# A change to a kernel

A Trainium2 kernel in raw Bass. Each change is traced through the code before it is run; then its result is given, and at the end why.

## The kernel

This version passes the check below. Parts that the changes do not touch are left out, as marked.

~~~python
import concourse.bass as bass
from concourse import mybir
from contextlib import ExitStack
import math
import numpy as np
P = 128
NS, NV, MU = 64, 96, 32
ROW = NS + NV
ROWA = ROW + 1
NW = 2 * NS + 2 * MU
OUTW = ROWA + MU
G = 4
SPARE = 8
EPS = 1e-5
NEIGHBORS = 16.0
UNROLL = 4
class Step:
    def __init__(self, i, c):
        self.i, self.c = i, c
        self.n = c if i is None else i * UNROLL + c
    def __add__(self, d):
        return Step(self.i, self.c + d)
    def slot(self, slots=2):
        return self.c % slots
    def round(self, slots=2):
        return self.c // slots if self.i is None else self.i * (UNROLL // slots) + self.c // slots
    def within(self, count):
        return self.i is not None or 0 <= self.c < count
def wait(eng, sem, count):
    if not isinstance(count, int) or count > 0:
        eng.wait_ge(sem, count)
def software_pipeline(eng, first, last, fill, drain, step):
    count = max(drain - fill + 1, 0) // UNROLL
    for k in range(first, fill):
        step(Step(None, k))
    if count:
        with eng.Fori(0, count, 1) as i:
            for u in range(UNROLL):
                step(Step(i, fill + u))
    for k in range(fill + UNROLL * count, last + 1):
        step(Step(None, k))
def gnn_program(nc, xa, src, dst, dst_rows, ea4, ea8t, fc_w1, fc_w2, lin1_s, lin1_v, lin2_a, lin2_b,
                sc_s, sc_v, ident, later, acc, out):
    fp32, i32 = mybir.dt.float32, mybir.dt.int32
    ALU, ACT = mybir.AluOpType, mybir.ActivationFunctionType
    NT = dst.shape[1]
    NPAIR = NT // 2
    NG = NT // G
    NODES = NT * P
# ... lines 50 to 52 left out
    with ExitStack() as ctx:
        def sb(name, shape, dt=fp32):
            return ctx.enter_context(nc.sbuf_tensor(name, shape, dt))
        def ps(name):
            return ctx.enter_context(nc.psum_tensor(name, [P, 512], fp32))
        def sem(name):
            return ctx.enter_context(nc.semaphore(name))
        ident_sb = sb("ident_sb", [P, P])
        later_sb = sb("later_sb", [P, 2 * P])
        fc_w1_sb = sb("fc_w1_sb", [8, NS])
        fc_w2_sb = sb("fc_w2_sb", [P, NW])
        lin1_s_sb = sb("lin1_s_sb", [P, NS])
        lin1_v_sb = sb("lin1_v_sb", [NV, NV])
        lin2_a_sb = sb("lin2_a_sb", [P, NS + 1 + MU])
        lin2_b_sb = sb("lin2_b_sb", [P, OUTW])
        sc_s_sb = sb("sc_s_sb", [P, NS])
        sc_v_sb = sb("sc_v_sb", [NV, NV])
        half_pi = sb("half_pi", [P, 1])
        minus_half = sb("minus_half", [P, G])
        dst_i = sb("dst_i", [P, NT], i32)
        dst_f = sb("dst_f", [P, NT])
        spare_row = sb("spare_row", [P, NT], i32)
        to_spare = sb("to_spare", [P, NT])
        ea4_sb = sb("ea4_sb", [P, NT, 4])
        zeros = sb("zeros", [P, SPARE * ROWA])
        src_sb = sb("src_sb", [P, UNROLL, 2], i32)
        x_sb = sb("x_sb", [P, UNROLL, 2, ROWA])
# ... lines 80 to 90 left out
        vq_sb = sb("vq_sb", [P, 2, MU, 3])
        feat_sb = sb("feat_sb", [P, UNROLL, 2, OUTW])
        same_sb = sb("same_sb", [P, 2, 3, P])
        junk_sb = sb("junk_sb", [P, 3, P])
        later_cnt = sb("later_cnt", [P, 2, 2])
        shift_sb = sb("shift_sb", [P, 2, 2])
        row_sb = sb("row_sb", [P, UNROLL, 2], i32)
        comb_sb = sb("comb_sb", [P, UNROLL, 2, ROWA])
        xn_sb = sb("xn_sb", [P, UNROLL, G, ROWA])
        cs_sb = sb("cs_sb", [P, UNROLL, G, ROWA])
        xnt_sb = sb("xnt_sb", [P, 2, 2, 4 * P])
        y_sb = sb("y_sb", [P, UNROLL, G, ROW])
        ang = sb("ang", [P, 2, G])
        turns = sb("turns", [P, 2, G])
        red = sb("red", [P, 2, G])
        redabs = sb("redabs", [P, 2, G])
        trig = sb("trig", [P, 2, 2, G])
# ... lines 108 to 111 left out
        rstd = sb("rstd", [P, UNROLL, G])
        minus_mean = sb("minus_mean", [P, G])
        shift = sb("shift", [P, UNROLL, G])
        XT, Z, F, PT, OUT, COMB = (ps(n) for n in ("XT", "Z", "F", "PT", "OUT", "COMB"))
        W = ctx.enter_context(nc.psum_tensor("W", [P, 2, 512], fp32))
        xnt_banks = ((XT, PT), (F, Z))
        sc_banks = ((W[:, 0, :], W[:, 1, :]), (OUT, COMB))
        consts = sem("consts")
        idx_in = sem("idx_in")
        zeroed_tile = sem("zeroed_tile")
        acc_zeroed = sem("acc_zeroed")
        prep = sem("prep")
        weights_scaled = sem("weights_scaled")
        gathered = [sem(f"gathered{s}") for s in range(UNROLL)]
        src_in = [sem(f"src_in{s}") for s in range(UNROLL)]
        e8_in = [sem(f"e8_in{s}") for s in range(UNROLL)]
        dstrow_in = [sem(f"dstrow_in{s}") for s in range(UNROLL)]
        scattered = [sem(f"scattered{j}") for j in range(2)]
        xt_ready, z_ready, f_ready, w_ready = sem("xt_ready"), sem("z_ready"), sem("f_ready"), sem("w_ready")
        prodt_ready, out_ready, comb_ready = sem("prodt_ready"), sem("out_ready"), sem("comb_ready")
        h_done, xt_copied, f_copied, pt_copied = sem("h_done"), sem("xt_copied"), sem("f_copied"), sem("pt_copied")
        out_copied, comb_copied = sem("out_copied"), sem("comb_copied")
        q_done, prod_done, feat_done = sem("q_done"), sem("prod_done"), sem("feat_done")
        same_done, row_done = sem("same_done"), sem("row_done")
        tm_done, ts_done, vq_done, cnt_done, spare_done = (sem(n) for n in ("tm_done", "ts_done", "vq_done", "cnt_done", "spare_done"))
        xn_in = [sem(f"xn_in{s}") for s in range(UNROLL)]
        acc_in = [sem(f"acc_in{s}") for s in range(UNROLL)]
        stored = [sem(f"stored{s}") for s in range(UNROLL)]
        xnt_ready, xnt_copied, sc_ready = sem("xnt_ready"), sem("xnt_copied"), sem("sc_ready")
        red_done, abs_done, trig_done = sem("red_done"), sem("abs_done"), sem("trig_done")
        mv_done, eps_done, rstd_done, norm_done = (sem(n) for n in ("mv_done", "eps_done", "rstd_done", "norm_done"))
        pool_passed, dve_passed, sp_passed = sem("pool_passed"), sem("dve_passed"), sem("sp_passed")
        ang_chain = sem("ang_chain")
        y_chain = sem("y_chain")
        stat_chain = sem("stat_chain")
        triga_done = sem("triga_done")
        shift_done = sem("shift_done")
        block = ctx.enter_context(nc.Block())
        N_CONSTS = 10
        @block.sync
        def _(sp):
            for to, frm in ((ident_sb, ident), (later_sb, later), (fc_w1_sb, fc_w1), (fc_w2_sb, fc_w2),
                            (lin1_s_sb, lin1_s), (lin1_v_sb, lin1_v), (lin2_a_sb, lin2_a),
                            (lin2_b_sb, lin2_b), (sc_s_sb, sc_s), (sc_v_sb, sc_v)):
                sp.dma_start(to[:, :], frm).then_inc(consts, 16)
            sp.wait_ge(zeroed_tile, 1)
            reps = acc.shape[0] // (SPARE * P)
            sp.dma_start(acc.rearrange("(p r k) c -> p r (k c)", p=P, k=SPARE),
                         zeros[:, :].rearrange("p (r c) -> p r c", r=1).to_broadcast([P, reps, SPARE * ROWA])
                         ).then_inc(acc_zeroed, 16)
            def load(k):
                wait(sp, gathered[k.slot(UNROLL)], k.round(UNROLL) * 32)
                sp.sem_inc(sp_passed, 1)
                sp.dma_start(src_sb[:, k.slot(UNROLL), :], src[k.n, :, :]).then_inc(src_in[k.slot(UNROLL)], 16)
                wait(sp, z_ready, (k + (1 - UNROLL)).n)
                sp.sem_inc(sp_passed, 1)
                sp.dma_start(e8_sb[:, k.slot(UNROLL), :], ea8t[k.n, :, :]).then_inc(e8_in[k.slot(UNROLL)], 16)
                wait(sp, same_done, (k + (1 - UNROLL)).n)
                sp.sem_inc(sp_passed, 1)
                sp.dma_start(dstrow_sb[:, k.slot(UNROLL), :, :],
                             dst_rows[k.n, :, :].rearrange("(o j) e -> o j e", o=1).to_broadcast([P, 2, P])
                             ).then_inc(dstrow_in[k.slot(UNROLL)], 16)
            software_pipeline(sp, 0, NPAIR - 1, UNROLL, NPAIR - 1, load)
            def load_nodes(g, first=False):
                wait(sp, y_chain, (g + (1 - UNROLL)).n * (2 * G))
                sp.sem_inc(sp_passed, 1)
                sp.dma_start(xn_sb[:, g.slot(UNROLL), :, :], xa_g[g.n, :, :]).then_inc(xn_in[g.slot(UNROLL)], 16)
                if first:
                    sp.wait_ge(scattered[0], 16 * NPAIR)
                    sp.wait_ge(scattered[1], 16 * NPAIR)
                sp.dma_start(cs_sb[:, g.slot(UNROLL), :, :], acc_g[g.n, :, :]).then_inc(acc_in[g.slot(UNROLL)], 16)
            load_nodes(Step(None, 0), first=True)
            software_pipeline(sp, 1, NG - 1, UNROLL, NG - 1, load_nodes)
        @block.gpsimd
        def _(pool):
            pool.memset(zeros[:, :], 0.0).then_inc(zeroed_tile, 1)
            pool.memset(half_pi[:, :], math.pi / 2).then_inc(prep, 1)
            pool.memset(minus_half[:, :], -0.5).then_inc(prep, 1)
            pool.iota(spare_row[:, :], pattern=[[0, NPAIR], [P, 2]], base=NODES, channel_multiplier=1).then_inc(prep, 1)
            def step(k):
                s = k + -4
                if s.within(NPAIR):
                    if s.i is None and s.c == 0:
                        pool.wait_ge(acc_zeroed, 16)
                    pool.wait_ge(comb_copied, (s + 1).n)
                    pool.wait_ge(row_done, (s + 1).n)
                    for j in range(2):
                        wait(pool, scattered[j], s.n * 16)
                    pool.sem_inc(pool_passed, 1)
                    for j in range(2):
                        pool.indirect_dma_start(
                            out=acc, out_offset=bass.IndirectOffsetOnAxis(ap=row_sb[:, s.slot(UNROLL), j:j + 1], axis=0),
                            in_=comb_sb[:, s.slot(UNROLL), j, :], in_offset=None, compute_op=ALU.add,
                        ).then_inc(scattered[j], 16)
                g = k + 3
                if g.within(NPAIR):
                    wait(pool, xt_ready, (g + (1 - UNROLL)).n)
                    wait(pool, q_done, (g + (1 - UNROLL)).n)
                    wait(pool, src_in[g.slot(UNROLL)], (g.round(UNROLL) + 1) * 16)
                    pool.sem_inc(pool_passed, 1)
                    for j in range(2):
                        pool.indirect_dma_start(
                            out=x_sb[:, g.slot(UNROLL), j, :], out_offset=None, in_=xa,
                            in_offset=bass.IndirectOffsetOnAxis(ap=src_sb[:, g.slot(UNROLL), j:j + 1], axis=0),
                        ).then_inc(gathered[g.slot(UNROLL)], 16)
            software_pipeline(pool, -3, NPAIR + 3, 4, NPAIR - 4, step)
            def node_step(k):
                pool.wait_ge(mv_done, (k + 1).n)
                wait(pool, shift_done, k.n)
                wait(pool, norm_done, (k + (1 - UNROLL)).n)
                pool.sem_inc(pool_passed, 1)
                s = k.slot(UNROLL)
                pool.tensor_scalar(vareps[:, :], meanvar[:, s, :, 1], EPS, None, ALU.add).then_inc(eps_done, 1)
                pool.tensor_scalar(minus_mean[:, :], meanvar[:, s, :, 0], -1.0, None, ALU.mult)
                pool.wait_ge(eps_done, (k + 1).n)
                pool.tensor_tensor(out=rstd[:, s, :], in0=vareps[:, :], in1=minus_half[:, :],
                                   op=ALU.pow).then_inc(rstd_done, 1)
                pool.wait_ge(rstd_done, (k + 1).n)
                pool.tensor_tensor(out=shift[:, s, :], in0=minus_mean[:, :], in1=rstd[:, s, :],
                                   op=ALU.mult).then_inc(shift_done, 1)
            software_pipeline(pool, 0, NG - 1, UNROLL, NG - 1, node_step)
        @block.tensor
        def _(pe):
            pe.wait_ge(consts, 16 * N_CONSTS)
            pe.wait_ge(weights_scaled, 1)
            def step(k):
                e = k + -4
                if e.within(NPAIR):
                    pe.wait_ge(feat_done, (e + 1).n)
                    pe.wait_ge(same_done, (e + 1).n)
                    wait(pe, comb_copied, e.n)
                    for j, b, f, start in ((0, 0, 0, True), (1, 1, 0, True), (1, 2, 1, False)):
                        last = nc.tensor.matmul(COMB[:, j * ROWA:(j + 1) * ROWA], same_sb[:, e.slot(), b, :],
                                                feat_sb[:, e.slot(UNROLL), f, 0:ROWA], start=start, stop=j == 0 or not start)
                    last.then_inc(comb_ready, 1)
                d = k + -2
                if d.within(NPAIR):
                    pe.wait_ge(pt_copied, (d + 1).n)
                    wait(pe, out_copied, d.n)
                    for j in range(2):
                        o = j * OUTW
                        nc.tensor.matmul(OUT[:, o:o + OUTW], pt_sb[:, d.slot(), (2 + j) * P:(3 + j) * P],
                                         lin2_b_sb[:, :], start=True, stop=False)
                        last = nc.tensor.matmul(OUT[:, o + NV:o + OUTW], pt_sb[:, d.slot(), j * P:(j + 1) * P],
                                                lin2_a_sb[:, :], start=False, stop=True)
                    last.then_inc(out_ready, 1)
                c = k + -1
                if c.within(NPAIR):
                    pe.wait_ge(prod_done, (c + 1).n)
                    wait(pe, pt_copied, c.n)
                    for j in range(2):
                        nc.tensor.transpose(PT[:, j * P:(j + 1) * P], pa_sb[:, c.slot(), j, :], ident_sb[:, :])
                    for j in range(2):
                        last = nc.tensor.transpose(PT[:, (2 + j) * P:(3 + j) * P], pb_sb[:, c.slot(), j, :], ident_sb[:, :])
                    last.then_inc(prodt_ready, 1)
                if k.within(NPAIR):
                    pe.wait_ge(xt_copied, (k + 1).n)
                    wait(pe, f_copied, k.n)
                    for j in range(2):
                        nc.tensor.matmul(F[:, j * ROW:j * ROW + NS], xt_sb[NS:P, k.slot(), (2 + j) * P:(3 + j) * P],
                                         lin1_s_sb[NS:P, :], start=True, stop=True)
                        last = nc.tensor.matmul(F[:, j * ROW + NS:(j + 1) * ROW],
                                                xt_sb[0:NV, k.slot(), j * P:(j + 1) * P],
                                                lin1_v_sb[:, :], start=True, stop=True)
                    last.then_inc(f_ready, 1)
                    pe.wait_ge(h_done, (k + 1).n)
                    wait(pe, prod_done, k.n)
                    for j in range(2):
                        last = nc.tensor.matmul(W[:, j, 0:NW], h_sb[j * NS:(j + 1) * NS, k.slot(), :],
                                                fc_w2_sb[j * NS:(j + 1) * NS, :], start=True, stop=True)
                    last.then_inc(w_ready, 1)
                a = k + 1
                if a.within(NPAIR):
                    wait(pe, e8_in[a.slot(UNROLL)], (a.round(UNROLL) + 1) * 16)
                    wait(pe, h_done, a.n)
                    for j in range(2):
                        last = nc.tensor.matmul(Z[j * NS:(j + 1) * NS, 0:P], fc_w1_sb[:, :],
                                                e8_sb[:, a.slot(UNROLL), j * P:(j + 1) * P], start=True, stop=True)
                    last.then_inc(z_ready, 1)
                    wait(pe, gathered[a.slot(UNROLL)], (a.round(UNROLL) + 1) * 32)
                    wait(pe, xt_copied, a.n)
                    for j in range(2):
                        nc.tensor.transpose(XT[:, j * P:(j + 1) * P], x_sb[:, a.slot(UNROLL), j, 0:P], ident_sb[:, :])
                        last = nc.tensor.transpose(XT[:, (2 + j) * P:(3 + j) * P], x_sb[:, a.slot(UNROLL), j, ROW - P:ROW], ident_sb[:, :])
                    last.then_inc(xt_ready, 1)
            software_pipeline(pe, -1, NPAIR + 3, 4, NPAIR - 2, step)
            pe.wait_ge(xt_copied, NPAIR)
            pe.wait_ge(pt_copied, NPAIR)
            pe.wait_ge(prod_done, NPAIR)
            pe.wait_ge(comb_copied, NPAIR)
            def node_step(k):
                if k.within(NG):
                    pe.wait_ge(xnt_copied, (k + 1).n)
                    wait(pe, y_chain, (k + -1).n * (2 * G))
                    for j in range(G):
                        bank = sc_banks[k.slot()][j // 2]
                        o = j % 2 * ROW
                        nc.tensor.matmul(bank[:, o:o + NV], xnt_sb[0:NV, k.slot(), j // 2, (j % 2) * P:(1 + j % 2) * P],
                                         sc_v_sb[:, :], start=True, stop=True)
                        last = nc.tensor.matmul(bank[:, o + NV:o + ROW], xnt_sb[NS:P, k.slot(), j // 2, (2 + j % 2) * P:(3 + j % 2) * P],
                                                sc_s_sb[NS:P, :], start=True, stop=True)
                    last.then_inc(sc_ready, 1)
                a = k + 1
                if a.within(NG):
                    wait(pe, xn_in[a.slot(UNROLL)], (a.round(UNROLL) + 1) * 16)
                    wait(pe, xnt_copied, (a + -1).n)
                    for b in range(2):
                        bank = xnt_banks[a.slot()][b]
                        for j in range(2):
                            nc.tensor.transpose(bank[:, j * P:(j + 1) * P], xn_sb[:, a.slot(UNROLL), 2 * b + j, 0:P], ident_sb[:, :])
                            last = nc.tensor.transpose(bank[:, (2 + j) * P:(3 + j) * P],
                                                       xn_sb[:, a.slot(UNROLL), 2 * b + j, ROW - P:ROW], ident_sb[:, :])
                    last.then_inc(xnt_ready, 1)
            software_pipeline(pe, -1, NG - 1, 1, NG - 2, node_step)
        @block.scalar
        def _(act):
            act.dma_start(dst_i[:, :], dst).then_inc(idx_in, 16)
            act.dma_start(ea4_sb[:, :, :], ea4).then_inc(idx_in, 16)
            def step(k):
                e = k + -4
                if e.within(NPAIR):
                    act.wait_ge(comb_ready, (e + 1).n)
                    for j in range(2):
                        wait(act, scattered[j], (e + (1 - UNROLL)).n * 16)
                    nc.scalar.copy(comb_sb[:, e.slot(UNROLL), :, :], COMB[:, 0:2 * ROWA].rearrange("p (j c) -> p j c", j=2)
                                   ).then_inc(comb_copied, 1)
                d = k + -2
                if d.within(NPAIR):
                    act.wait_ge(out_ready, (d + 1).n)
                    wait(act, comb_ready, (d + (1 - UNROLL)).n)
                    nc.scalar.copy(feat_sb[:, d.slot(UNROLL), :, :], OUT[:, 0:2 * OUTW].rearrange("p (j c) -> p j c", j=2)
                                   ).then_inc(out_copied, 1)
                c = k + -1
                if c.within(NPAIR):
                    act.wait_ge(prodt_ready, (c + 1).n)
                    wait(act, out_ready, (c + -1).n)
                    nc.scalar.copy(pt_sb[:, c.slot(), :], PT[:, :]).then_inc(pt_copied, 1)
                if k.within(NPAIR):
                    act.wait_ge(f_ready, (k + 1).n)
                    wait(act, prod_done, (k + -1).n)
                    nc.scalar.copy(f_sb[:, k.slot(), :, :], F[:, 0:2 * ROW].rearrange("p (j c) -> p j c", j=2)
                                   ).then_inc(f_copied, 1)
                a = k + 1
                if a.within(NPAIR):
                    act.wait_ge(z_ready, (a + 1).n)
                    wait(act, w_ready, (a + -1).n)
                    nc.scalar.activation(h_sb[:, a.slot(), :], Z[:, 0:P], ACT.Silu, scale=1.0 / math.sqrt(8.0)
                                         ).then_inc(h_done, 1)
                    act.wait_ge(xt_ready, (a + 1).n)
                    nc.scalar.copy(xt_sb[:, a.slot(), :], XT[:, :]).then_inc(xt_copied, 1)
            software_pipeline(act, -1, NPAIR + 3, 7, NPAIR - 2, step)
            act.wait_ge(prep, 3)
            def node_step(k):
                a = k + 1
                if a.within(NG):
                    act.wait_ge(red_done, (a + 1).n)
                    wait(act, triga_done, (a + -1).n)
                    nc.scalar.activation(redabs[:, a.slot(), :], red[:, a.slot(), :], ACT.Abs).then_inc(abs_done, 1)
                    nc.scalar.activation(trig[:, a.slot(), 1, :], red[:, a.slot(), :], ACT.Sin)
                    act.wait_ge(abs_done, (a + 1).n)
                    nc.scalar.activation(trig[:, a.slot(), 0, :], redabs[:, a.slot(), :], ACT.Sin,
                                         bias=half_pi[:, :], scale=-1.0).then_inc(trig_done, 1)
                    act.wait_ge(xnt_ready, (a + 1).n)
                    wait(act, sc_ready, (a + -1).n)
                    for b in range(2):
                        last = nc.scalar.copy(xnt_sb[:, a.slot(), b, :], xnt_banks[a.slot()][b][:, :])
                    last.then_inc(xnt_copied, 1)
                s = k + -2
                if s.within(NG):
                    act.wait_ge(shift_done, (s + 1).n)
                    t = s.slot(UNROLL)
                    for j in range(G):
                        last = nc.scalar.activation(y_sb[:, t, j, :], y_sb[:, t, j, :], ACT.Identity,
                                                    bias=shift[:, t, j:j + 1], scale=rstd[:, t, j:j + 1])
                    last.then_inc(norm_done, 1)
                    act.wait_ge(norm_done, (s + 1).n)
                    act.dma_start(out_g[s.n, :, :], y_sb[:, t, :, :]).then_inc(stored[t], 16)
            software_pipeline(act, -1, NG + 1, 2, NG - 2, node_step)
            for s in range(UNROLL):
                act.wait_ge(stored[s], 16 * len(range(s, NG, UNROLL)))
        @block.vector
        def _(dve):
            dve.wait_ge(consts, 16 * N_CONSTS)
            s64, s32 = 1.0 / math.sqrt(NS), 1.0 / math.sqrt(MU)
            s96 = 1.0 / math.sqrt(NS + MU) / math.sqrt(NEIGHBORS)
            for w, s in ((fc_w2_sb, s64), (lin1_s_sb, s64), (lin1_v_sb, s32), (sc_s_sb, s64), (sc_v_sb, s32),
                         (lin2_a_sb, s96), (lin2_b_sb, s96)):
                last = nc.vector.tensor_scalar(w[:, :], w[:, :], s, None, ALU.mult)
            last.then_inc(ang_chain, 1)
            dve.wait_ge(ang_chain, 1)
            nc.vector.tensor_scalar(lin2_a_sb[0:NS, NS:NS + 1], lin2_a_sb[0:NS, NS:NS + 1], 0.1, None, ALU.mult)
            nc.vector.tensor_scalar(lin2_b_sb[NV:P, :], lin2_b_sb[NV:P, :], 1.0 / math.sqrt(3.0), None,
# ... lines 404 to 407 left out
            dve.wait_ge(idx_in, 32)
            nc.vector.tensor_copy(dst_f[:, :], dst_i[:, :]).then_inc(ang_chain, 1)
            dve.wait_ge(ang_chain, 3)
            dve.wait_ge(prep, 3)
            nc.vector.tensor_tensor(to_spare[:, :], spare_row[:, :], dst_f[:, :], ALU.subtract).then_inc(ang_chain, 1)
            dve.wait_ge(ang_chain, 4)
            def step(k):
                d = k + -3
                if d.within(NPAIR):
# ... lines 417 to 430 left out
                    nc.vector.tensor_tensor(o[:, :, 0:NV], o[:, :, 0:NV],
                                            vq_sb[:, :, :, :].rearrange("p j c o -> p j (c o)"),
                                            ALU.add).then_inc(feat_done, 1)
                    dve.wait_ge(same_done, (d + 1).n)
                    for j in range(2):
# ... lines 436 to 446 left out
                if k.within(NPAIR):
                    wait(dve, gathered[k.slot(UNROLL)], (k.round(UNROLL) + 1) * 32)
                    nc.vector.tensor_tensor(q_sb[:, k.slot(UNROLL), :, :], ea4_sb[:, bass.ds(k.n * 2, 2), :],
                                            x_sb[:, k.slot(UNROLL), :, ROW:ROWA].to_broadcast([P, 2, 4]),
                                            ALU.mult).then_inc(q_done, 1)
                if d.within(NPAIR):
                    dve.wait_ge(spare_done, (d + 1).n)
                    for j in range(2):
                        wait(dve, scattered[j], (d + (1 - UNROLL)).n * 16)
                    nc.vector.tensor_tensor(row_sb[:, d.slot(UNROLL), :], shift_sb[:, d.slot(), :],
                                            dst_f[:, bass.ds(d.n * 2, 2)], ALU.add).then_inc(row_done, 1)
                if k.within(NPAIR):
                    f, q = f_sb[:, k.slot(), :, :], q_sb[:, k.slot(UNROLL), :, :]
                    w = W[:, :, 0:NW]
                    dve.wait_ge(q_done, (k + 1).n)
                    dve.wait_ge(f_copied, (k + 1).n)
                    nc.vector.tensor_tensor(tm_sb[:, :, :, :], f[:, :, NS:ROW].rearrange("p j (d c) -> p j d c", d=3),
# ... lines 464 to 471 left out
                    nc.vector.tensor_reduce(ts_sb[:, :, :], tm_sb[:, :, :, :].rearrange("p j d c -> p j c d"),
                                            mybir.AxisListType.X, ALU.add).then_inc(ts_done, 1)
                    for j in range(2):
                        nc.vector.scalar_tensor_tensor(
# ... lines 476 to 485 left out
            MAGIC = 1.5 * 2.0 ** 23
            PI = 3.1415925
            LINKS = 6
            def angle(a):
# ... lines 490 to 495 left out
                dve.wait_ge(ang_chain, at + 1)
                nc.vector.tensor_scalar(tu, an, 1.0 / (2.0 * math.pi), MAGIC, ALU.mult, ALU.add).then_inc(ang_chain, 1)
                yield
                dve.wait_ge(ang_chain, at + 2)
                nc.vector.tensor_scalar(tu, tu, MAGIC, None, ALU.subtract).then_inc(ang_chain, 1)
                yield
                for n, c in enumerate((C1, C2, C3)):
                    dve.wait_ge(ang_chain, at + 3 + n)
                    nc.vector.scalar_tensor_tensor(an, tu, -c, an, ALU.mult, ALU.add).then_inc(ang_chain, 1)
                    yield
                dve.wait_ge(ang_chain, at + 6)
                wait(dve, trig_done, (a + -1).n)
                nc.vector.tensor_scalar(red[:, a.slot(), :], an, -PI, PI, ALU.max, ALU.min).then_inc(red_done, 1)
                yield
            def node_step(k):
                a = k + 2
                links = angle(a) if a.within(NG) else iter(())
                if k.within(NG):
                    t = k.slot(UNROLL)
                    ta = trig_a[:, k.slot(), :, :]
                    dve.wait_ge(triga_done, (k + 1).n)
                    dve.wait_ge(sc_ready, (k + 1).n)
                    wait(dve, stored[t], k.round(UNROLL) * 16)
                    for j in range(G):
                        o = j % 2 * ROW
                        nc.vector.scalar_tensor_tensor(y_sb[:, t, j, :], sc_banks[k.slot()][j // 2][:, o:o + ROW],
                                                       ta[:, 0, j:j + 1], xn_sb[:, t, j, 0:ROW],
                                                       ALU.mult, ALU.add).then_inc(y_chain, 1)
                        next(links, None)
                    for j in range(G):
                        dve.wait_ge(y_chain, k.n * 2 * G + (j + 1))
                        nc.vector.scalar_tensor_tensor(y_sb[:, t, j, :], cs_sb[:, t, j, 0:ROW],
                                                       ta[:, 1, j:j + 1], y_sb[:, t, j, :],
                                                       ALU.mult, ALU.add).then_inc(y_chain, 1)
                        next(links, None)
                    for j in range(G):
                        dve.wait_ge(y_chain, k.n * 2 * G + G + (j + 1))
                        nc.vector.bn_stats(stats[:, j, :], y_sb[:, t, j, :]).then_inc(stat_chain, 1)
                    for j in range(G):
                        dve.wait_ge(stat_chain, k.n * G + (j + 1))
                        dve.sem_inc(dve_passed, 1)
                        last = nc.vector.bn_aggr(meanvar[:, t, j, :], stats[:, j, :])
                    last.then_inc(mv_done, 1)
                for _ in links:
                    pass
                b = k + 1
                if b.within(NG):
                    dve.wait_ge(trig_done, (b + 1).n)
                    attr = xn_sb[:, b.slot(UNROLL), :, ROW:ROWA].rearrange("p g o -> p o g")
                    nc.vector.tensor_tensor(trig_a[:, b.slot(), :, :], trig[:, b.slot(), :, :],
                                            attr.to_broadcast([P, 2, G]), ALU.mult).then_inc(triga_done, 1)
            software_pipeline(dve, -2, NG - 1, UNROLL, NG - 3, node_step)
def layouts(x, src, dst, edge_attr_4, edge_attr_8, node_vec1, sc_w0, sc_w1, lin1_w0, lin1_w1, fc_w1,
# ... lines 549 to 552 left out
    xa = np.zeros((rows, ROWA), f32)
# ... lines 554 to 558 left out
    ea4 = np.zeros((rows, 4), f32)
    ea4[:e] = edge_attr_4
    ea8 = np.zeros((rows, 8), f32)
    ea8[:e] = edge_attr_8
    def by_component(w, rows_grouped, cols_grouped):
        u, c = w.shape
        m = np.zeros((u, 3, c, 3), f32)
        for d in range(3):
            m[:, d, :, d] = w
        if rows_grouped:
            m = m.transpose(1, 0, 2, 3).reshape(3 * u, c, 3)
        else:
            m = m.reshape(3 * u, c, 3)
        if cols_grouped:
            m = m.transpose(0, 2, 1)
        return np.ascontiguousarray(m.reshape(3 * u, 3 * c))
    lin2_a = np.zeros((P, NS + 1 + MU), f32)
    lin2_a[:NS, :NS] = lin2_w0[:NS]
    lin2_a[:NS, NS] = lin3_w[:NS, 0]
    lin2_a[NS:, NS + 1:] = lin2_w1[:NS]
    lin2_b = np.zeros((P, OUTW), f32)
    lin2_b[:NV, :NV] = by_component(lin2_w1[NS:], True, False)
    lin2_b[NV:, NV:ROW] = lin2_w0[NS:]
    lin2_b[NV:, ROW] = lin3_w[NS:, 0]
    order = np.arange(P)
    return {
        "xa": xa,
        "src": np.ascontiguousarray(src_p.reshape(P, tiles // 2, 2).transpose(1, 0, 2)),
        "dst": dst_p.reshape(P, tiles),
        "dst_rows": np.ascontiguousarray(dst_p.reshape(P, tiles).T).reshape(tiles // 2, 2, P),
        "ea4": ea4.reshape(P, tiles, 4),
        "ea8t": np.ascontiguousarray(ea8.reshape(P, tiles // 2, 2, 8).transpose(1, 3, 2, 0)).reshape(tiles // 2, 8, 2 * P),
        "fc_w1": np.asarray(fc_w1),
        "fc_w2": np.concatenate([fc_w2, fc_w2]),
        "lin1_s": np.concatenate([lin1_w0, lin1_w0]),
        "lin1_v": by_component(lin1_w1, False, True),
        "lin2_a": lin2_a,
        "lin2_b": lin2_b,
        "sc_s": np.concatenate([sc_w0, sc_w0]),
        "sc_v": by_component(sc_w1, False, False),
        "ident": np.eye(P, dtype=f32),
        "later": (np.arange(2 * P)[None, :] > order[:, None]).astype(f32),
    }
def kernel(x, src, dst, edge_attr_4, edge_attr_8, node_vec1, L0_gnn_sc_w0, L0_gnn_sc_w1, L0_gnn_lin1_w0,
           L0_gnn_lin1_w1, L0_gnn_fc_w1, L0_gnn_fc_w2, L0_gnn_lin2_w0, L0_gnn_lin2_w1, L0_gnn_lin3_w):
    import concourse.bacc as bacc
    from concourse.bass_utils import run_bass_kernel_spmd
    n = x.shape[0]
    tiles = -(-max(n + 1, src.shape[0]) // (P * 2 * G)) * 2 * G
# ... lines 608 to 611 left out
    args = {k: nc.dram_tensor(k, a.shape, mybir.dt.from_np(a.dtype), kind="ExternalInput").ap()
            for k, a in arrays.items()}
    args["acc"] = nc.dram_tensor("acc", [(tiles + SPARE) * P, ROWA], mybir.dt.float32, kind="Internal").ap()
    args["out"] = nc.dram_tensor("out", [tiles * P, ROW], mybir.dt.float32, kind="ExternalOutput").ap()
# ... lines 616 to 620 left out
~~~

## The check

Each version is built for the chip and then run in the instruction-level simulator with its race detector on. The run must end, and the outputs must be finite and agree with the reference within bounds. A version can fail by a data race, a semaphore race, a deadlock, NaN or inf, wrong values, a read of memory that it has not written, or a refusal by the build. The simulator fills memory that was never written with NaN and refuses most reads of bytes that still belong to an earlier tile.

## Change 1, to the kernel above

~~~diff
--- before.py
+++ after.py
@@ -11,6 +11,9 @@
 OUTW = ROWA + MU
 G = 4
 SPARE = 8
+RING = 20
+AHEAD = 20
+CATCH_UP = 4
 EPS = 1e-5
 NEIGHBORS = 16.0
 UNROLL = 4
@@ -26,6 +29,13 @@
         return self.c // slots if self.i is None else self.i * (UNROLL // slots) + self.c // slots
     def within(self, count):
         return self.i is not None or 0 <= self.c < count
+class Gather(Step):
+    def __init__(self, i, each, c):
+        self.i, self.each, self.c, self.n = i, each, c, i * each + c
+    def __add__(self, d):
+        return Gather(self.i, self.each, self.c + d)
+    def round(self, slots=2):
+        return self.i * (self.each // slots) + self.c // slots
 def wait(eng, sem, count):
     if not isinstance(count, int) or count > 0:
         eng.wait_ge(sem, count)
@@ -39,8 +49,8 @@
                 step(Step(i, fill + u))
     for k in range(fill + UNROLL * count, last + 1):
         step(Step(None, k))
-def gnn_program(nc, xa, src, dst, dst_rows, ea4, ea8t, fc_w1, fc_w2, lin1_s, lin1_v, lin2_a, lin2_b,
-                sc_s, sc_v, ident, later, acc, out):
+def gnn_program(nc, xa, x_last, src, dst, dst_rows, ea4, ea8t, fc_w1, fc_w2, lin1_s, lin1_v, lin2_a, lin2_b,
+                sc_a, sc_b, ident, later, acc, out):
     fp32, i32 = mybir.dt.float32, mybir.dt.int32
     ALU, ACT = mybir.AluOpType, mybir.ActivationFunctionType
     NT = dst.shape[1]
@@ -65,8 +75,8 @@
         lin1_v_sb = sb("lin1_v_sb", [NV, NV])
         lin2_a_sb = sb("lin2_a_sb", [P, NS + 1 + MU])
         lin2_b_sb = sb("lin2_b_sb", [P, OUTW])
-        sc_s_sb = sb("sc_s_sb", [P, NS])
-        sc_v_sb = sb("sc_v_sb", [NV, NV])
+        sc_a_sb = sb("sc_a_sb", [P, ROW])
+        sc_b_sb = sb("sc_b_sb", [P, NS])
         half_pi = sb("half_pi", [P, 1])
         minus_half = sb("minus_half", [P, G])
         dst_i = sb("dst_i", [P, NT], i32)
@@ -94,11 +104,13 @@
         junk_sb = sb("junk_sb", [P, 3, P])
         later_cnt = sb("later_cnt", [P, 2, 2])
         shift_sb = sb("shift_sb", [P, 2, 2])
-        row_sb = sb("row_sb", [P, UNROLL, 2], i32)
-        comb_sb = sb("comb_sb", [P, UNROLL, 2, ROWA])
+        row_sb = sb("row_sb", [P, RING, 2], i32)
+        comb_sb = sb("comb_sb", [P, RING, 2, ROWA])
         xn_sb = sb("xn_sb", [P, UNROLL, G, ROWA])
         cs_sb = sb("cs_sb", [P, UNROLL, G, ROWA])
-        xnt_sb = sb("xnt_sb", [P, 2, 2, 4 * P])
+        xl_sb = sb("xl_sb", [P, UNROLL, P])
+        xnt_a_sb = sb("xnt_a_sb", [P, 2, G, P])
+        xnt_b_sb = sb("xnt_b_sb", [P, 2, P])
         y_sb = sb("y_sb", [P, UNROLL, G, ROW])
         ang = sb("ang", [P, 2, G])
         turns = sb("turns", [P, 2, G])
@@ -115,7 +127,7 @@
         XT, Z, F, PT, OUT, COMB = (ps(n) for n in ("XT", "Z", "F", "PT", "OUT", "COMB"))
         W = ctx.enter_context(nc.psum_tensor("W", [P, 2, 512], fp32))
         xnt_banks = ((XT, PT), (F, Z))
-        sc_banks = ((W[:, 0, :], W[:, 1, :]), (OUT, COMB))
+        sc_banks = (W[:, 0, :], W[:, 1, :], OUT, COMB)
         consts = sem("consts")
         idx_in = sem("idx_in")
         zeroed_tile = sem("zeroed_tile")
@@ -135,11 +147,13 @@
         same_done, row_done = sem("same_done"), sem("row_done")
         tm_done, ts_done, vq_done, cnt_done, spare_done = (sem(n) for n in ("tm_done", "ts_done", "vq_done", "cnt_done", "spare_done"))
         xn_in = [sem(f"xn_in{s}") for s in range(UNROLL)]
+        xl_in = [sem(f"xl_in{s}") for s in range(UNROLL)]
         acc_in = [sem(f"acc_in{s}") for s in range(UNROLL)]
         stored = [sem(f"stored{s}") for s in range(UNROLL)]
         xnt_ready, xnt_copied, sc_ready = sem("xnt_ready"), sem("xnt_copied"), sem("sc_ready")
         red_done, abs_done, trig_done = sem("red_done"), sem("abs_done"), sem("trig_done")
         mv_done, eps_done, rstd_done, norm_done = (sem(n) for n in ("mv_done", "eps_done", "rstd_done", "norm_done"))
+        comb_free = sem("comb_free")
         pool_passed, dve_passed, sp_passed = sem("pool_passed"), sem("dve_passed"), sem("sp_passed")
         ang_chain = sem("ang_chain")
         y_chain = sem("y_chain")
@@ -152,7 +166,7 @@
         def _(sp):
             for to, frm in ((ident_sb, ident), (later_sb, later), (fc_w1_sb, fc_w1), (fc_w2_sb, fc_w2),
                             (lin1_s_sb, lin1_s), (lin1_v_sb, lin1_v), (lin2_a_sb, lin2_a),
-                            (lin2_b_sb, lin2_b), (sc_s_sb, sc_s), (sc_v_sb, sc_v)):
+                            (lin2_b_sb, lin2_b), (sc_a_sb, sc_a), (sc_b_sb, sc_b)):
                 sp.dma_start(to[:, :], frm).then_inc(consts, 16)
             sp.wait_ge(zeroed_tile, 1)
             reps = acc.shape[0] // (SPARE * P)
@@ -176,6 +190,7 @@
                 wait(sp, y_chain, (g + (1 - UNROLL)).n * (2 * G))
                 sp.sem_inc(sp_passed, 1)
                 sp.dma_start(xn_sb[:, g.slot(UNROLL), :, :], xa_g[g.n, :, :]).then_inc(xn_in[g.slot(UNROLL)], 16)
+                sp.dma_start(xl_sb[:, g.slot(UNROLL), :], x_last[g.n, :, :]).then_inc(xl_in[g.slot(UNROLL)], 16)
                 if first:
                     sp.wait_ge(scattered[0], 16 * NPAIR)
                     sp.wait_ge(scattered[1], 16 * NPAIR)
@@ -188,33 +203,52 @@
             pool.memset(half_pi[:, :], math.pi / 2).then_inc(prep, 1)
             pool.memset(minus_half[:, :], -0.5).then_inc(prep, 1)
             pool.iota(spare_row[:, :], pattern=[[0, NPAIR], [P, 2]], base=NODES, channel_multiplier=1).then_inc(prep, 1)
-            def step(k):
-                s = k + -4
-                if s.within(NPAIR):
-                    if s.i is None and s.c == 0:
-                        pool.wait_ge(acc_zeroed, 16)
-                    pool.wait_ge(comb_copied, (s + 1).n)
-                    pool.wait_ge(row_done, (s + 1).n)
-                    for j in range(2):
-                        wait(pool, scattered[j], s.n * 16)
-                    pool.sem_inc(pool_passed, 1)
-                    for j in range(2):
-                        pool.indirect_dma_start(
-                            out=acc, out_offset=bass.IndirectOffsetOnAxis(ap=row_sb[:, s.slot(UNROLL), j:j + 1], axis=0),
-                            in_=comb_sb[:, s.slot(UNROLL), j, :], in_offset=None, compute_op=ALU.add,
-                        ).then_inc(scattered[j], 16)
-                g = k + 3
-                if g.within(NPAIR):
-                    wait(pool, xt_ready, (g + (1 - UNROLL)).n)
-                    wait(pool, q_done, (g + (1 - UNROLL)).n)
-                    wait(pool, src_in[g.slot(UNROLL)], (g.round(UNROLL) + 1) * 16)
-                    pool.sem_inc(pool_passed, 1)
-                    for j in range(2):
-                        pool.indirect_dma_start(
-                            out=x_sb[:, g.slot(UNROLL), j, :], out_offset=None, in_=xa,
-                            in_offset=bass.IndirectOffsetOnAxis(ap=src_sb[:, g.slot(UNROLL), j:j + 1], axis=0),
-                        ).then_inc(gathered[g.slot(UNROLL)], 16)
-            software_pipeline(pool, -3, NPAIR + 3, 4, NPAIR - 4, step)
+            pool.sem_inc(comb_free, RING)
+            def gather(g):
+                wait(pool, xt_ready, (g + (1 - UNROLL)).n)
+                wait(pool, q_done, (g + (1 - UNROLL)).n)
+                wait(pool, src_in[g.slot(UNROLL)], (g.round(UNROLL) + 1) * 16)
+                pool.sem_inc(pool_passed, 1)
+                for j in range(2):
+                    pool.indirect_dma_start(
+                        out=x_sb[:, g.slot(UNROLL), j, :], out_offset=None, in_=xa,
+                        in_offset=bass.IndirectOffsetOnAxis(ap=src_sb[:, g.slot(UNROLL), j:j + 1], axis=0),
+                    ).then_inc(gathered[g.slot(UNROLL)], 16)
+            def scatter(n, slot):
+                pool.wait_ge(row_done, n + 1)
+                pool.wait_ge(comb_copied, n + 1)
+                for j in range(2):
+                    wait(pool, scattered[j], n * 16)
+                if not isinstance(n, int) or n > 0:
+                    pool.sem_inc(comb_free, 1)
+                for j in range(2):
+                    pool.indirect_dma_start(
+                        out=acc, out_offset=bass.IndirectOffsetOnAxis(ap=row_sb[:, slot, j:j + 1], axis=0),
+                        in_=comb_sb[:, slot, j, :], in_offset=None, compute_op=ALU.add,
+                    ).then_inc(scattered[j], 16)
+            ahead = min(AHEAD, NPAIR)
+            software_pipeline(pool, 0, ahead - 1, UNROLL, ahead - 1, gather)
+            pool.wait_ge(acc_zeroed, 16)
+            scatter(0, 0)
+            def bodies(g0, s0, gathers, count):
+                if count > 0:
+                    with pool.Fori(0, count, 1) as i:
+                        for u in range(RING):
+                            if u * gathers // RING < (u + 1) * gathers // RING:
+                                g = u * gathers // RING
+                                gather(Gather(i, gathers, g0 + g))
+                            scatter(i * RING + (s0 + u), (s0 + u) % RING)
+            fewer = RING - UNROLL
+            catch_up = min(CATCH_UP, (NPAIR - ahead) // fewer)
+            bodies(ahead, 1, fewer, catch_up)
+            g0, s0 = ahead + catch_up * fewer, 1 + catch_up * RING
+            even = (NPAIR - g0) // RING
+            bodies(g0, s0, RING, even)
+            for g in range(g0 + even * RING, NPAIR):
+                gather(Step(None, g))
+                scatter(g - g0 + s0, (g - g0 + s0) % RING)
+            for n in range(s0 + NPAIR - g0, NPAIR):
+                scatter(n, n % RING)
             def node_step(k):
                 pool.wait_ge(mv_done, (k + 1).n)
                 wait(pool, shift_done, k.n)
@@ -300,28 +334,29 @@
             pe.wait_ge(prod_done, NPAIR)
             pe.wait_ge(comb_copied, NPAIR)
             def node_step(k):
-                if k.within(NG):
-                    pe.wait_ge(xnt_copied, (k + 1).n)
-                    wait(pe, y_chain, (k + -1).n * (2 * G))
-                    for j in range(G):
-                        bank = sc_banks[k.slot()][j // 2]
-                        o = j % 2 * ROW
-                        nc.tensor.matmul(bank[:, o:o + NV], xnt_sb[0:NV, k.slot(), j // 2, (j % 2) * P:(1 + j % 2) * P],
-                                         sc_v_sb[:, :], start=True, stop=True)
-                        last = nc.tensor.matmul(bank[:, o + NV:o + ROW], xnt_sb[NS:P, k.slot(), j // 2, (2 + j % 2) * P:(3 + j % 2) * P],
-                                                sc_s_sb[NS:P, :], start=True, stop=True)
-                    last.then_inc(sc_ready, 1)
                 a = k + 1
                 if a.within(NG):
                     wait(pe, xn_in[a.slot(UNROLL)], (a.round(UNROLL) + 1) * 16)
                     wait(pe, xnt_copied, (a + -1).n)
-                    for b in range(2):
-                        bank = xnt_banks[a.slot()][b]
-                        for j in range(2):
-                            nc.tensor.transpose(bank[:, j * P:(j + 1) * P], xn_sb[:, a.slot(UNROLL), 2 * b + j, 0:P], ident_sb[:, :])
-                            last = nc.tensor.transpose(bank[:, (2 + j) * P:(3 + j) * P],
-                                                       xn_sb[:, a.slot(UNROLL), 2 * b + j, ROW - P:ROW], ident_sb[:, :])
+                    wait(pe, xl_in[a.slot(UNROLL)], (a.round(UNROLL) + 1) * 16)
+                    bank_a, bank_b = xnt_banks[a.slot()]
+                    nc.tensor.transpose(bank_b[:, 0:P], xl_sb[:, a.slot(UNROLL), :], ident_sb[:, :])
+                    for j in range(G):
+                        last = nc.tensor.transpose(bank_a[:, j * P:(j + 1) * P], xn_sb[:, a.slot(UNROLL), j, 0:P], ident_sb[:, :])
                     last.then_inc(xnt_ready, 1)
+                if k.within(NG):
+                    pe.wait_ge(xnt_copied, (k + 1).n)
+                    for j in range(G):
+                        if k.i is not None or k.c > 0:
+                            pe.wait_ge(y_chain, (k + -1).n * (2 * G) + (j + 1))
+                        nc.tensor.matmul(sc_banks[j][:, 0:ROW], xnt_a_sb[:, k.slot(), j, :],
+                                         sc_a_sb[:, :], start=True, stop=False)
+                    for j in range(G):
+                        r = j * (ROW - P)
+                        last = nc.tensor.matmul(sc_banks[j][:, NV:ROW], xnt_b_sb[r:r + ROW - P, k.slot(), :],
+                                                sc_b_sb[r:r + ROW - P, :], start=False, stop=True,
+                                                )
+                    last.then_inc(sc_ready, 1)
             software_pipeline(pe, -1, NG - 1, 1, NG - 2, node_step)
         @block.scalar
         def _(act):
@@ -331,9 +366,8 @@
                 e = k + -4
                 if e.within(NPAIR):
                     act.wait_ge(comb_ready, (e + 1).n)
-                    for j in range(2):
-                        wait(act, scattered[j], (e + (1 - UNROLL)).n * 16)
-                    nc.scalar.copy(comb_sb[:, e.slot(UNROLL), :, :], COMB[:, 0:2 * ROWA].rearrange("p (j c) -> p j c", j=2)
+                    act.wait_ge(comb_free, (e + 1).n)
+                    nc.scalar.copy(comb_sb[:, e.n % RING, :, :], COMB[:, 0:2 * ROWA].rearrange("p (j c) -> p j c", j=2)
                                    ).then_inc(comb_copied, 1)
                 d = k + -2
                 if d.within(NPAIR):
@@ -373,9 +407,9 @@
                                          bias=half_pi[:, :], scale=-1.0).then_inc(trig_done, 1)
                     act.wait_ge(xnt_ready, (a + 1).n)
                     wait(act, sc_ready, (a + -1).n)
-                    for b in range(2):
-                        last = nc.scalar.copy(xnt_sb[:, a.slot(), b, :], xnt_banks[a.slot()][b][:, :])
-                    last.then_inc(xnt_copied, 1)
+                    bank_a, bank_b = xnt_banks[a.slot()]
+                    nc.scalar.copy(xnt_a_sb[:, a.slot(), :, :].rearrange("p j e -> p (j e)"), bank_a[:, :])
+                    nc.scalar.copy(xnt_b_sb[:, a.slot(), :], bank_b[:, 0:P]).then_inc(xnt_copied, 1)
                 s = k + -2
                 if s.within(NG):
                     act.wait_ge(shift_done, (s + 1).n)
@@ -394,7 +428,7 @@
             dve.wait_ge(consts, 16 * N_CONSTS)
             s64, s32 = 1.0 / math.sqrt(NS), 1.0 / math.sqrt(MU)
             s96 = 1.0 / math.sqrt(NS + MU) / math.sqrt(NEIGHBORS)
-            for w, s in ((fc_w2_sb, s64), (lin1_s_sb, s64), (lin1_v_sb, s32), (sc_s_sb, s64), (sc_v_sb, s32),
+            for w, s in ((fc_w2_sb, s64), (lin1_s_sb, s64), (lin1_v_sb, s32), (sc_a_sb[0:NV, :], s32), (sc_a_sb[NV:P, :], s64), (sc_b_sb, s64),
                          (lin2_a_sb, s96), (lin2_b_sb, s96)):
                 last = nc.vector.tensor_scalar(w[:, :], w[:, :], s, None, ALU.mult)
             last.then_inc(ang_chain, 1)
@@ -451,9 +485,8 @@
                                             ALU.mult).then_inc(q_done, 1)
                 if d.within(NPAIR):
                     dve.wait_ge(spare_done, (d + 1).n)
-                    for j in range(2):
-                        wait(dve, scattered[j], (d + (1 - UNROLL)).n * 16)
-                    nc.vector.tensor_tensor(row_sb[:, d.slot(UNROLL), :], shift_sb[:, d.slot(), :],
+                    dve.wait_ge(comb_free, (d + 1).n)
+                    nc.vector.tensor_tensor(row_sb[:, d.n % RING, :], shift_sb[:, d.slot(), :],
                                             dst_f[:, bass.ds(d.n * 2, 2)], ALU.add).then_inc(row_done, 1)
                 if k.within(NPAIR):
                     f, q = f_sb[:, k.slot(), :, :], q_sb[:, k.slot(UNROLL), :, :]
@@ -517,8 +550,7 @@
                     dve.wait_ge(sc_ready, (k + 1).n)
                     wait(dve, stored[t], k.round(UNROLL) * 16)
                     for j in range(G):
-                        o = j % 2 * ROW
-                        nc.vector.scalar_tensor_tensor(y_sb[:, t, j, :], sc_banks[k.slot()][j // 2][:, o:o + ROW],
+                        nc.vector.scalar_tensor_tensor(y_sb[:, t, j, :], sc_banks[j][:, 0:ROW],
                                                        ta[:, 0, j:j + 1], xn_sb[:, t, j, 0:ROW],
                                                        ALU.mult, ALU.add).then_inc(y_chain, 1)
                         next(links, None)
@@ -580,9 +612,13 @@
     lin2_b[:NV, :NV] = by_component(lin2_w1[NS:], True, False)
     lin2_b[NV:, NV:ROW] = lin2_w0[NS:]
     lin2_b[NV:, ROW] = lin3_w[NS:, 0]
+    sc_a = np.zeros((P, ROW), f32)
+    sc_a[:NV, :NV] = by_component(sc_w1, False, False)
+    sc_a[NV:, NV:] = sc_w0[:P - NV]
     order = np.arange(P)
     return {
         "xa": xa,
+        "x_last": np.ascontiguousarray(xa[:, P:ROW].reshape(tiles // G, P, G * (ROW - P))),
         "src": np.ascontiguousarray(src_p.reshape(P, tiles // 2, 2).transpose(1, 0, 2)),
         "dst": dst_p.reshape(P, tiles),
         "dst_rows": np.ascontiguousarray(dst_p.reshape(P, tiles).T).reshape(tiles // 2, 2, P),
@@ -594,8 +630,8 @@
         "lin1_v": by_component(lin1_w1, False, True),
         "lin2_a": lin2_a,
         "lin2_b": lin2_b,
-        "sc_s": np.concatenate([sc_w0, sc_w0]),
-        "sc_v": by_component(sc_w1, False, False),
+        "sc_a": sc_a,
+        "sc_b": np.concatenate([sc_w0[P - NV:]] * G),
         "ident": np.eye(P, dtype=f32),
         "later": (np.arange(2 * P)[None, :] > order[:, None]).astype(f32),
     }
~~~

### Trace

1. The hunks in order:
 - Constants: `RING`, `AHEAD` and `CATCH_UP` (20, 20, 4).
 - `Gather`, a `Step` with its own trip size.
 - Signature: `x_last`, `sc_a`, `sc_b`.
 - SBUF: `sc_a_sb`, `sc_b_sb`; `row_sb` and `comb_sb` go from 4 to 20 slots; `xl_sb`, `xnt_a_sb`, `xnt_b_sb`.
 - PSUM: `sc_banks` becomes four single-buffered banks.
 - Semaphores: `xl_in`, `comb_free`.
 - SP: constant list; `xl_sb` load.
 - Pool: the combined step becomes `gather`, `scatter` and `bodies`.
 - PE node step: transposes first, then two matmuls per bank.
 - ACT: `comb_free` wait, ring slot, two copies.
 - DVE: scaling list, `comb_free` wait, bank index.
 - Host: `sc_a`, `x_last`, `sc_b`.

2. `Gather` indices. In the first catch-up body `each` is 16 and g0 is 20: trip 0 gives n = 20, slot 0, round 5; trip 1 gives n = 36, slot 0, round 4 + 5 = 9. 36 // 4 is 9, so these agree. With `each` 20 the round advances 5 per trip, also right since 20 is a multiple of 4.

3. Ring reuse: may ACT overwrite `comb_sb` slot 0 for pair 20 before scatter 0 has read it? ACT needs `comb_free` at 21. Pool gives 20 at the start and one in each `scatter(n)` with n > 0, after waiting `scattered[j]` for n*16. So 21 appears in scatter 1, after both scatters of pair 0 reached 16. The Trainium skill's DMA page says the full 16 means the data has landed. DVE uses the same wait for `row_sb`. Only Pool increments `comb_free`. Closed.

4. `acc_zeroed`. It stands directly before `scatter(0, 0)`, and every other scatter comes later on Pool. Closed.

5. Opening run: gathers 0 to 19 precede any scatter. Gather 19 waits `xt_ready` and `q_done` at 16. Those need gathers 0 to 15 and the engines running on; combined rows up to pair 19 fit the ring without any scatter. The `src_in` loads wait on `gathered`, the `e8` loads on `z_ready`, the dst rows on `same_done`; none of these waits on a scatter. No block here.

6. What does `scatter(n)` need from PE? It waits `comb_copied` at n + 1. COMB for e = n is issued at PE step k = n + 4, and step n + 3 comes first on that in-order program. That earlier step has `a = k + 1` = n + 4 and `wait(pe, gathered[a.slot(UNROLL)], (a.round(UNROLL) + 1) * 32)`. ACT agrees: its copy of pair n is in step n + 4, after step n + 3 waited `xt_ready` at n + 5. So gather n + 4 must be issued before Pool stops at scatter n, unless n + 4 is past the last pair. The old Pool step had scatter k-4 after gathers through k + 2, that is n + 6, so it met this.

7. Run the catch-up bodies. The test `u * gathers // RING < (u + 1) * gathers // RING` with 16 and 20 gives no gather at u = 0, 5, 10, 15 and one at every other u. Before a body, the next gather and next scatter are: body 0: 20 and 1; body 1: 36 and 21; body 2: 52 and 41; body 3: 68 and 61. After four: 84 and 81.

8. Body 3 in detail. At u = 0 scatter 61 has gathers through 67 and needs 65. At u = 5 scatter 66 has gathers through 71 and needs 70. At u = 10 scatter 71 has gathers through 75 and needs 75, just enough. At u = 15 scatter 76 has gathers through 79 and needs 80. Gather 80 stands at u = 16, behind it on Pool.

9. Can anything release it? Pool is at `pool.wait_ge(comb_copied, n + 1)`, value 77. PE at step 79 waits `gathered[0]` for (20 + 1) * 32 = 672. Pairs 0, 4, ..., 76 have given 20 * 32 = 640, and the last 32 come only from gather 80. ACT at step 79 waits `xt_ready` at 81. COMB of pair 76 is in PE step 80. That is a cycle among Pool, PE and ACT, with no other incrementer of `gathered[0]`. `row_done` at 77 is no obstacle: DVE's row for d = 76 is in step 79, with pair 79 gathered.

10. Is body 3 reached? `catch_up = min(CATCH_UP, (NPAIR - ahead) // fewer)` is 4 when NPAIR is at least 84. With NPAIR below 84 at most three bodies run, the tail starts no tighter than 68 against 61, and each tail scatter follows a gather seven or more ahead while gathers are left, so nothing blocks. The input sizes are not printed. NPAIR is half of `tiles`, and 84 pairs means about 21 thousand rows of edges or nodes. The `even` loop of 20 per body exists only for NPAIR of at least 104, which points to a large count. In that loop the gap would be three as well, also below four.

11. PE node step. Bank j is rewritten by `sc_a` only after `y_chain` reaches (k-1)*8 + j + 1, the read of that bank for node group k-1. The `start=True` matmul covers all 160 columns; the `start=False` one adds into columns 96 to 159, whose bits were just set. Operands at partitions r = 0, 32, 64, 96 match on both sides. The K=32 weights hold `sc_w0[32:]` four times, and `sc_a` rows 96 to 127 hold `sc_w0[:32]`, so the contraction is complete. Matmuls start and complete in program order by the skill's TensorE page. How the chip treats the full-array write and the row-tile write to one bank is spaced by three matmuls on other banks; the order keeps the sums right.

12. PE against ACT in the node phase: transposes of a wait `xnt_copied` at a-1 and copies of a wait `sc_ready` at a-1, issued later in the PE step for k = a-1 but needing only copy k. No cycle. `xl_sb` slot reuse waits `y_chain` at (g-3)*8, after the transposes of g-4. Row ordering in `x_last` must match `xa_g`, whose definition is left out.

13. Constants and space: ten loads still, as `N_CONSTS`; `sc_a_sb` is scaled in two row parts, 0 to 95 and 96 to 127. `comb_sb` grows from 5,152 to 25,760 bytes per partition; the total cannot be formed from the printed lines.

14. Weighing. The one fault found is the gather-scatter cycle at scatter 76, certain on every schedule if NPAIR is 84 or more; the rest closes on printed lines except `x_last` order and the space total. The forecast is a deadlock, with the unprinted size as the main doubt.

Verdict before the run: it deadlocks (chance of passing: 12 in 100).

### Result

The version deadlocked.

~~~text
DeadlockException: Deadlock detected!
simulate(): machine quiescent with 6 timeline(s) still parked — deadlock:
  Core 0: ACT waits for PE, PE waits for PL, PL waits for ACT.
  The program has branches, so an instruction said to be still to come may never run.
  Core 0: ACT is stuck at I-2690 (TensorCopy, kernel.py:395): xt_ready (Sem124) is 80 and must be >= 81. PE I-2042 (Matmult, kernel.py:329) adds 1 on each pass of its loop, and PE is stuck in that loop at I-2164; 6 more instructions would add to it.
  Core 0: PE is stuck at I-2164 (EventSemaphore, just before kernel.py:328): gathered0 (Sem106) is 640 and must be >= 672. PL I-443 (DMACopy, kernel.py:213) adds 16 on each pass of its loop, and PL is stuck in that loop at I-802; 23 more instructions would add to it.
  Core 0: PL is stuck at I-802 (RegisterAlu, just before kernel.py:225): comb_copied (Sem136) is 76 and must be >= 77. ACT I-2654 (TensorCopy, kernel.py:370) adds 1 on each pass of its loop, and ACT is stuck in that loop at I-2690; 8 more instructions would add to it.
  Core 0: DVE is stuck at I-4395 (FusedRegOps, just before kernel.py:483): gathered0 (Sem106) is 640 and must be >= 672. PL I-443 (DMACopy, kernel.py:213) adds 16 on each pass of its loop, and PL is stuck in that loop at I-802; 23 more instructions would add to it.
  Core 0: SP is stuck at I-160 (EventSemaphore, just before kernel.py:185): same_done (Sem140) is 78 and must be >= 79. DVE I-3207 (TensorScalarPtr, kernel.py:461) adds 1 on each pass of its loop, and DVE is stuck in that loop at I-4395; 8 more instructions would add to it.
~~~

## Trying a fix

Steps 6 to 9 already found it: PL waits for `comb_copied` 77 (at 76) at scatter 76, PE for `gathered0` 672 (at 640), ACT for `xt_ready` 81 (at 80). `CATCH_UP = 4` is the fault: the lead must stay at four. Three bodies leave 68 against 61.

~~~diff
--- before.py
+++ after.py
@@ -14,5 +14,5 @@
 RING = 20
 AHEAD = 20
-CATCH_UP = 4
+CATCH_UP = 3
 EPS = 1e-5
 NEIGHBORS = 16.0
~~~

The tightest scatter of body 2 is 56, with gathers through 63 and 60 needed; the even loop and the tail keep a lead of seven while gathers are left. Group starts stay multiples of four and ring slots still start at 1, so no count or space grows. The node phase, never reached in this run, is the remaining risk, above all the order of `x_last` against the left-out `xa_g` and the two matmuls per bank. Chance of passing: 84 in 100.

The patched version passed the check.

The pass confirms that three catch-up bodies end the deadlock and that the node phase runs; the patched version was not run on a chip. It cures the fault, and gives up the fourth body. `AHEAD = 24` is another place, untested. "the lead must stay at four" should say at least four. "no count" grows is too strong: `even = (NPAIR - g0) // RING` can gain a trip. `xa_g` was left out, as the forecast said.

## Why change 1 failed

The rule is that `scatter(n)` needs gather n + 4 issued before it wherever that pair exists, since Pool runs both in one order. It comes from the PE offsets `e = k + -4` and `a = k + 1`. Before the change, `s = k + -4` and `g = k + 3` in one Pool step kept the distance fixed.

A chip would hang too (not run): the in-order programs wait on each other, and the Trainium skill's page on debugging hangs names unsatisfiable semaphore waits as a cause.

The trace in hindsight. The forecast was right. Steps 6 to 9 decided it: the need for gather n + 4, then the count to scatter 76 and gather 80.

Step 12 has one false detail: the copies' wait on `sc_ready` is said to be "issued later in the PE step for k = a-1". The value a - 1 is reached by group a - 2, in PE step k = a - 2, before the transposes of a. Its finding of no cycle stands.

The result settles step 10's doubt: Pool stopped inside the fourth body, so NPAIR is at least 84. The order of `x_last` rows, which step 12 left to the unprinted `xa_g`, is settled in the simulator by the patched version, which keeps it and passes.

To carry over. When one in-order queue issues both the loads that feed a software pipeline and the stores that drain it, and a change gives them different rates, compute the load lead at the tightest store of every part, the uneven bodies and the loops after them. It must be at least the lead that the pipeline needs before that store can be issued, which is four pairs here, except where no such load is left.
